# A change to a kernel

A Trainium2 kernel in raw Bass. Each change is traced through the code before it is run; then its result is given, and at the end why.

## The inputs

From the reference program:

~~~python
kernel_name = 'mk_decoder_preln_d4_seqx_r8_1f1ff6'
~~~

The reference program's inputs, by name, type and shape:

~~~text
x: float32 [8, 256, 128]
ctx_1024: float32 [8, 512, 128]
mask_BxSxS2_ik1: int32 [8, 256, 512]
mask_SxS2_ik0: int32 [256, 512]
L0_attn_wq: float32 [128, 1024]
L0_attn_wk_down: float32 [128, 64]
L0_attn_wv_down: float32 [128, 64]
L0_attn_wk_up: float32 [32, 128]
L0_attn_wv_up: float32 [32, 128]
L0_attn_wo: float32 [1024, 128]
L0_xattn_w_q: float32 [128, 128]
L0_xattn_w_k: float32 [128, 128]
L0_xattn_w_v: float32 [128, 128]
L0_xattn_w_o: float32 [128, 128]
L0_ffn_gate_w: float32 [16, 128]
L0_ffn_w1: float32 [16, 128, 512]
L0_ffn_w2: float32 [16, 512, 128]
L1_attn_Wq: float32 [8, 128, 16]
L1_attn_bq: float32 [8, 16]
L1_attn_Wk: float32 [8, 128, 16]
L1_attn_bk: float32 [8, 16]
L1_attn_Wv: float32 [8, 128, 16]
L1_attn_bv: float32 [8, 16]
L1_attn_Wc2q: float32 [8, 16, 8]
L1_attn_bc2q: float32 [8, 8]
L1_attn_Wo: float32 [128, 128]
L1_attn_bo: float32 [128]
L1_attn_g1: float32 [128]
L1_attn_beta1: float32 [128]
L1_attn_g2: float32 [128]
L1_attn_beta2: float32 [128]
L1_attn_W1: float32 [128, 512]
L1_attn_b1: float32 [512]
L1_attn_Wm: float32 [512, 8]
L1_attn_bm: float32 [8]
L1_attn_Wqo: float32 [8, 512]
L1_attn_bqo: float32 [512]
L1_attn_W2: float32 [512, 128]
L1_attn_b2: float32 [128]
L1_xattn_Wq: float32 [128, 128]
L1_xattn_bq: float32 [128]
L1_xattn_Wk: float32 [128, 128]
L1_xattn_bk: float32 [128]
L1_xattn_Wv: float32 [128, 128]
L1_xattn_bv: float32 [128]
L1_xattn_Wo: float32 [128, 128]
L1_xattn_bo: float32 [128]
L1_ffn_gate_query: float32 [16, 128]
L1_ffn_log_temp: float32 []
L1_ffn_w1: float32 [16, 128, 512]
L1_ffn_b1: float32 [16, 512]
L1_ffn_w2: float32 [16, 512, 128]
L1_ffn_b2: float32 [16, 128]
L2_attn_Wq: float32 [128, 1024]
L2_attn_Wkv: float32 [128, 512]
L2_attn_Wo: float32 [1024, 128]
L2_attn_bo: float32 [128]
L2_xattn_Wq: float32 [128, 128]
L2_xattn_bq: float32 [128]
L2_xattn_Wk: float32 [128, 128]
L2_xattn_bk: float32 [128]
L2_xattn_Wv: float32 [128, 128]
L2_xattn_bv: float32 [128]
L2_ffn_gate_w: float32 [8, 128]
L2_ffn_expert_gate: float32 [8, 352, 128]
L2_ffn_expert_up: float32 [8, 352, 128]
L2_ffn_expert_down: float32 [8, 128, 352]
L2_ffn_shared_gate: float32 [352, 128]
L2_ffn_shared_up: float32 [352, 128]
L2_ffn_shared_down: float32 [128, 352]
L3_attn_Wa: float32 [3072, 128]
L3_attn_Wout_w: float32 [128, 1024]
L3_attn_Wout_b: float32 [128]
L3_xattn_Wq: float32 [128, 128]
L3_xattn_bq: float32 [128]
L3_xattn_Wk: float32 [128, 128]
L3_xattn_bk: float32 [128]
L3_xattn_Wv: float32 [128, 128]
L3_xattn_bv: float32 [128]
L3_xattn_Wo: float32 [128, 128]
L3_xattn_bo: float32 [128]
L3_ffn_router_w: float32 [32, 128]
L3_ffn_router_b: float32 [32]
L3_ffn_weights1: float32 [32, 128, 32]
L3_ffn_bias1: float32 [32, 32]
L3_ffn_weights2: float32 [32, 32, 128]
L3_ffn_bias2: float32 [32, 128]
~~~

## The kernel

This version passes the check below. Parts that the changes do not touch are left out, as marked.

~~~python
import concourse.bass as bass
from concourse import mybir
from concourse.alu_op_type import AluOpType as ALU
from contextlib import ExitStack
import numpy as np
F32 = mybir.dt.float32
BF16 = mybir.dt.bfloat16
I32 = mybir.dt.int32
U32 = mybir.dt.uint32
ACT = mybir.ActivationFunctionType
AX = mybir.AxisListType.X
P = 128
B = 8
S = 256
QT = S // P
# ... lines 16 to 21 stand in the diff
MASKED = -1e30
class Step:
    def __init__(self, sem, per_pass):
        self.sem, self.per_pass = sem, per_pass
    def after(self, b, k):
        return b * self.per_pass + (k + 1)
def wait_step(eng, step, b, k):
    eng.wait_ge(step.sem, step.after(b, k))
class Semaphores:
    def __init__(self, nc, ctx, prefix):
        self.nc, self.ctx, self.prefix, self.used, self.steps = nc, ctx, prefix, [], []
    def __call__(self, name):
        self.used.append(self.ctx.enter_context(self.nc.semaphore(self.prefix + name)))
        return self.used[-1]
    def step(self, name, per_pass):
        self.steps.append(Step(self(name), per_pass))
        return self.steps[-1]
    def start(self, eng):
        for step in self.steps:
            eng.sem_inc(step.sem, 1)
# ... lines 42 to 54 left out
def attention(nc, x_sb, const, w, cfg):
    H, hd, nkeys = cfg["heads"], cfg["hd"], cfg["nkeys"]
    causal, cross, rope = cfg.get("causal"), cfg.get("cross"), cfg.get("rope")
    masked, latent = cfg.get("masked"), cfg.get("latent")
    mask_each = cfg.get("mask_each")
    masked = masked or mask_each
# ... lines 61 to 67 left out
    small = hd < 32
    gh = 4 if small else hpc
    groups = H // gh
    hpu = 1 if nkeys == KX else 2
    units = H // hpu
# ... lines 73 to 79 left out
    with ExitStack() as ctx:
        sb = lambda n, s, d=F32: ctx.enter_context(nc.sbuf_tensor(cfg["name"] + n, s, d))
        ps = lambda n, s, d=F32: ctx.enter_context(nc.psum_tensor(cfg["name"] + n, s, d))
        sem = Semaphores(nc, ctx, cfg["name"])
# ... lines 84 to 92 left out
        if latent:
            k_up = sb("k_up", [64, nkc, P])
            v_up = sb("v_up", [64, vcols])
            lat = sb("lat", [64, 2, S])
# ... lines 97 to 106 left out
        if mask_each:
            row_max = sb("row_max", [P, QT])
            some = sb("some", [P, QT])
            some_diag = sb("some_diag", [P, QT, P], BF16)
            some_row = sb("some_row", [P, S])
# ... lines 112 to 116 left out
        xT = sb("xT", [P, S])
        src = sb("src", [P, KX]) if cross else xT
        if small:
            whole = {"q": sb("q_whole", [P, S]), "k": sb("k_whole", [P, nkeys])}
            rest = {"q": sb("q_rest", [P, S]), "k": sb("k_rest", [P, nkeys])}
# ... lines 122 to 127 stand in the diff
            qm = sb("qm", [P, 2, H, S])
            kT = sb("kT", [P, 2, nkc, nkeys])
        v = sb("v", [P, 2, nkt, H, 32]) if small else sb("v", [P, 2, nkt, vcols])
# ... lines 131 to 145 stand in the diff
            items += [("some", 0, "act")]
# ... lines 147 to 150 left out
        else:
            for c in range(nqc):
# ... lines 153 to 182 stand in the diff
        qm_done = sem.step("qm_done", H)
        if small:
            q_split = sem.step("q_split", 4)
# ... lines 186 to 198 stand in the diff
        per_sum = 2 if small else 1
        sum_steps = sem.step("sum_steps", per_sum * groups)
        o_done = sem.step("o_done", groups)
        y_full = sem.step("y_full", 1)
        x_done = sem.step("x_done", QT * (2 if out_bias else 1))
# ... lines 204 to 211 left out
            loads += [(b_o[:], w["b_o"].broadcast_to([P, P]))]
# ... lines 213 to 260 stand in the diff
            eng.tensor_tensor(part[:, 0, :], x[:], zero, ALU.add).then_inc(steps.sem, 1)
            wait_step(eng, steps, b, 1)
            eng.tensor_tensor(r[:], x[:], part[:, 0, :], ALU.subtract).then_inc(steps.sem, 1)
            wait_step(eng, steps, b, 2)
            eng.tensor_tensor(part[:, 1, :], r[:], zero, ALU.add).then_inc(steps.sem, 1)
            wait_step(eng, steps, b, 3)
            eng.tensor_tensor(part[:, 2, :], r[:], part[:, 1, :], ALU.subtract).then_inc(steps.sem, 1)
        with nc.Block() as block:
            @block.sync
            def _(sp):
# ... lines 271 to 273 left out
                if masked and not mask_each:
                    sp.dma_start(mask_in[:, 0, :], w["mask_q"]).then_inc(mask_loaded, 16)
                    sp.wait_ge(mask_made, 1)
# ... lines 277 to 285 stand in the diff
                            wait_step(sp, mask_steps, b, 0)
                            sp.dma_start(mask_in[:], w["masks"][bass.ds(b, 1)].rearrange("a p m k -> p (a m) k")).then_inc(
                                masks_in.sem, 16)
                    if kind == "split":
                        wait_step(sp, q_split, b, 4)
                        sp.dma_start(q_dram[0:3].rearrange("i p k -> p i k"), parts["q"][:]).then_inc(q_stored.sem, 16)
                        sp.dma_start(q_dram[3:5].rearrange("i p k -> p i k"), parts["q"][:, 0:2, :]).then_inc(
# ... lines 293 to 308 stand in the diff
            def _(pool):
                pool.memset(m_rows[:], 0.0).then_inc(ready, 1)
                pool.memset(mparts[:], 0.0).then_inc(ready, 1)
                if small:
# ... lines 313 to 318 stand in the diff
                if rope:
                    pool.wait_ge(weights, nloads)
                def step(kind, k, b, par):
                    if kind == "ln":
                        wait_step(pool, ln_done, b, QT * 2 + 1)
# ... lines 324 to 337 stand in the diff
                            out = qm[r, par, cfg["pairs"][items[k][1]][j], :] if is_q else kT[r, par, items[k][1], :]
                            pool.tensor_tensor(out, turned[r, k % 2, 0, :], turned[r, k % 2, 1, :],
                                               ALU.add).then_inc((qm_done if is_q else k_turned).sem, 1)
                passes(pool, step)
            @block.vector
            def _(dve):
                dve.wait_ge(ready, n_ready)
# ... lines 345 to 353 left out
                def step(kind, k, b, par):
                    if kind == "ln":
# ... lines 356 to 360 left out
                            dve.bn_aggr(mean_var[:, t, :], stats[:, t, :]).then_inc(ln_done.sem, 1)
# ... lines 362 to 368 stand in the diff
                        if mask_each:
# ... lines 370 to 375 left out
                            dve.tensor_reduce(row_max[:], mask_q[:], AX, ALU.max).then_inc(mask_steps.sem, 1)
                            wait_step(dve, mask_steps, b, 3)
                            dve.tensor_scalar(some[:], row_max[:], 0.5 * MASKED_FINITE, None, ALU.is_gt).then_inc(mask_steps.sem, 1)
                            wait_step(dve, mask_steps, b, 4)
                            for t in range(QT):
# ... lines 381 to 400 stand in the diff
                            elif kind == "q":
                                wait_step(dve, k_turned, b, 0)
                            elif a >= 2:
                                wait_step(dve, k_turned, b, 2 * (a - 1))
# ... lines 405 to 411 stand in the diff
                                if not small:
                                    last = dve.tensor_tensor(v[:, par, t, :], bank[:, t * P:(t + 1) * P], b_v[:], ALU.add)
                                    continue
# ... lines 415 to 451 stand in the diff
                            dve.memset(fill[:], 0.0)
# ... lines 453 to 457 left out
                        wait_step(dve, sum_steps, b, per_sum * (g + 1))
# ... lines 459 to 465 stand in the diff
                                              outputs(groups, par)[:, 0, t * P:(t + 1) * P].rearrange("p (a k) -> p a k", a=1),
                                              ALU.add).then_inc(x_done.sem, 1)
                        if out_bias:
                            wait_step(dve, x_done, b, QT)
                            for t in range(QT):
                                dve.tensor_tensor(x_sb[:, bass.ds(b * QT + t, 1), :], x_sb[:, bass.ds(b * QT + t, 1), :],
                                                  b_o[:].rearrange("p (a k) -> p a k", a=1), ALU.add).then_inc(x_done.sem, 1)
                passes(dve, step)
            @block.scalar
# ... lines 475 to 500 stand in the diff
                            if hpc == 1:
                                last = act.activation(qm[:, par, a, :], bank[:, 0:S], ACT.Copy)
                            else:
# ... lines 504 to 510 stand in the diff
                            elif a == 0 and mask_each:
                                two_back(act, t_full, b)
# ... lines 513 to 530 stand in the diff
# ... lines 531 to 534 left out
# ... lines 535 to 540 stand in the diff
                pe.wait_ge(ready, n_ready)
# ... lines 542 to 544 left out
                def step(kind, k, b, par):
# ... lines 546 to 556 stand in the diff
                                last = pe.transpose(bank[:, t * P:(t + 1) * P], xn[:, t, :], const["ident"][:])
                        elif kind == "some":
                            wait_step(pe, mask_steps, b, mask_steps.per_pass)
                            for t in range(QT):
# ... lines 561 to 571 stand in the diff
                                last = pe.matmul(bank[:, S:2 * S], w_qr[:, a * P:(a + 1) * P], xT[:], start=True, stop=True)
                        elif kind == "k":
# ... lines 574 to 580 stand in the diff
# ... lines 581 to 583 left out
                        elif kind == "v":
                            width = min(BANK, vcols)
                            for j in range(BANK // width):
# ... lines 587 to 592 left out
                                else:
# ... lines 594 to 614 stand in the diff
                                seen_keys = P * (t + 1) if causal else nkeys
# ... lines 616 to 620 left out
# ... lines 621 to 631 stand in the diff
                            wait_step(pe, exp_done, b, 0)
                        for j in range(hpu):
                            h = u * hpu + j
                            for col, t, q0, nq in pieces:
# ... lines 636 to 645 stand in the diff
                                    last = pe.matmul(out[:, 0:P], const["ident_bf"][:], const["causal_k"][:], start=False,
                                                     stop=True, skip_group_check=True)
                        last.then_inc(t_full.sem, 1)
# ... lines 649 to 655 stand in the diff
                        for i, (col, t, q0, nq) in enumerate(pieces):
# ... lines 657 to 678 left out
                    if kind == "project":
                        wait_step(pe, o_done, b, groups)
# ... lines 681 to 689 left out
def normalize_all(nc, x_sb, xn, xT, const, name, to_dram=None):
    with ExitStack() as ctx:
        sb = lambda n, s, d=F32: ctx.enter_context(nc.sbuf_tensor(name + n, s, d))
        sem = Semaphores(nc, ctx, name)
# ... lines 694 to 740 left out
def ffn_argmax_experts(nc, x_sb, const, w, cfg):
# ... lines 742 to 746 left out
    with ExitStack() as ctx:
        sb = lambda n, s, d=F32: ctx.enter_context(nc.sbuf_tensor(cfg["name"] + n, s, d))
        sem = Semaphores(nc, ctx, cfg["name"])
        xn = sb("xn", [P, NT, P])
        xT = sb("xT", [P, NT * P])
# ... lines 752 to 766 left out
        ps = ctx.enter_context(nc.psum_tensor(cfg["name"] + "ps", [P, 8, BANK], F32))
# ... lines 768 to 772 left out
        t_full, x_done = sem.step("t_full", 1), sem.step("x_done", 1)
# ... lines 774 to 868 left out
def ffn_dense_experts(nc, x_sb, const, w, cfg):
# ... lines 870 to 874 left out
    with ExitStack() as ctx:
        sb = lambda n, s, d=F32: ctx.enter_context(nc.sbuf_tensor(cfg["name"] + n, s, d))
        sem = Semaphores(nc, ctx, cfg["name"])
        xn = sb("xn", [P, NT, P])
        xT = sb("xT", [P, NT * P])
# ... lines 880 to 896 left out
        ps = ctx.enter_context(nc.psum_tensor(cfg["name"] + "ps", [P, 8, BANK], F32))
# ... lines 898 to 905 left out
        t_full, x_done = sem.step("t_full", 1), sem.step("x_done", 1)
# ... lines 907 to 1040 left out
def ffn_capacity_experts(nc, x_sb, const, w, cfg):
# ... lines 1042 to 1046 left out
    PT = PLACES // P
    with ExitStack() as ctx:
        sb = lambda n, s, d=F32: ctx.enter_context(nc.sbuf_tensor(cfg["name"] + n, s, d))
        sem = Semaphores(nc, ctx, cfg["name"])
        xn = sb("xn", [P, NT, P])
        xT = sb("xT", [P, NT * P])
# ... lines 1053 to 1056 left out
        small = sb("small", [P, 6, NT])
# ... lines 1058 to 1063 left out
        zeros = sb("zeros", [P, PT, P])
# ... lines 1065 to 1068 left out
        back = sb("back", [P, NT, P])
        slot_dram = nc.dram_tensor(cfg["name"] + "slot_dram", (PLACES, P), F32, kind="Internal").ap()
        y_dram = nc.dram_tensor(cfg["name"] + "y_dram", (PLACES, P), F32, kind="Internal").ap()
        ps = ctx.enter_context(nc.psum_tensor(cfg["name"] + "ps", [P, 8, BANK], F32))
# ... lines 1073 to 1081 left out
        x_done = sem("x_done")
# ... lines 1083 to 1228 left out
        sb = lambda n, s, d=F32: ctx.enter_context(nc.sbuf_tensor(cfg["name"] + n, s, d))
        sem = Semaphores(nc, ctx, cfg["name"])
        xn = sb("xn", [P, NT, P])
        xT = sb("xT", [P, NT * P])
# ... lines 1233 to 1258 left out
        ps = ctx.enter_context(nc.psum_tensor(cfg["name"] + "ps", [P, 8, BANK], F32))
# ... lines 1260 to 1439 left out
def attention_fidelity(nc, x_sb, y_all, const, w, name):
    H, HD, NQ = 8, 16, 8
# ... lines 1442 to 1444 left out
        sb = lambda n, s, d=F32: ctx.enter_context(nc.sbuf_tensor(name + n, s, d))
        sem = Semaphores(nc, ctx, name)
# ... lines 1447 to 1454 left out
        xn, xT = sb("xn", [P, QT, P]), sb("xT", [P, S])
# ... lines 1456 to 1467 left out
        mx, negm = sb("mx", [P, H, QT]), sb("negm", [P, H, QT])
# ... lines 1469 to 1472 left out
        ps = ctx.enter_context(nc.psum_tensor(name + "ps", [P, 8, BANK], F32))
        loaded, ready = sem("loaded"), sem("ready")
        ln_done, ln_pool = sem.step("ln_done", 3 * QT + 1), sem.step("ln_pool", 1)
        made = sem.step("made", 6)
        copied = sem.step("copied", 6)
        v_out, c_steps, normed = sem.step("v_out", 1), sem.step("c_steps", 4), sem.step("normed", 1)
        masked = sem.step("masked", 2 * H)
# ... lines 1480 to 1485 left out
        sum_steps, o_done = sem.step("sum_steps", 4), sem.step("o_done", 2)
# ... lines 1487 to 1698 left out
def fidelity_tail(nc, x_sb, y_all, const, w, name):
    FF, NQ = 512, 8
# ... lines 1701 to 1703 left out
        sb = lambda n, s, d=F32: ctx.enter_context(nc.sbuf_tensor(name + n, s, d))
        sem = Semaphores(nc, ctx, name)
# ... lines 1706 to 1715 left out
        qmT, turns, whole = sb("qmT", [NQ, BANK]), sb("turns", [NQ, BANK]), sb("whole", [NQ, BANK])
        folded, neg = sb("folded", [NQ, BANK]), sb("neg", [NQ, BANK])
        tanh, cosine, qeT = sb("tanh", [NQ, BANK]), sb("cosine", [NQ, BANK]), sb("qeT", [NQ, BANK])
        quarter = sb("quarter", [NQ, 1])
        ffT = sb("ffT", [P, BANK])
        ps = ctx.enter_context(nc.psum_tensor(name + "ps", [P, 8, BANK], F32))
# ... lines 1722 to 1725 left out
        f_full, f_out, t_full, y_done = sem.step("f_full", 1), sem.step("f_out", 1), sem.step("t_full", 1), sem.step("y_done", 1)
# ... lines 1727 to 1820 left out
        sem = Semaphores(nc, ctx, name)
# ... lines 1822 to 1836 left out
    const = {n: ctx.enter_context(nc.sbuf_tensor("const_" + n, list(a.shape), BF16 if n in BF16_CONSTS else F32))
             for n, a in const_in.items()}
    with ExitStack() as own:
        sem = Semaphores(nc, own, "start_")
# ... lines 1841 to 1855 left out
def decoder(nc, x, out, const_in, layers):
    steps = {"L0f": ffn_capacity_experts, "L1f": ffn_choosing_experts, "L2f": ffn_dense_experts, "L3f": ffn_argmax_experts,
             "L1a": attention_fidelity_layer}
    with ExitStack() as ctx:
        x_sb = ctx.enter_context(nc.sbuf_tensor("x_sb", [P, NT, P], F32))
        const = load_constants(nc, ctx, x_sb, x, const_in)
# ... lines 1862 to 1867 left out
        with nc.semaphore("stored") as stored, nc.Block() as block:
# ... lines 1869 to 1941 left out
    order=[h for p in pairs for h in p]
    half=lambda a: np.concatenate([a[...,32:],a[...,:32]],-1)
# ... lines 1944 to 2004 left out
        return nc.dram_tensor(name, arrays[name].shape, mybir.dt.from_np(arrays[name].dtype), kind="ExternalInput").ap()
# ... lines 2006 to 2017 left out
~~~

## The check

Each version is built for the chip and then run in the instruction-level simulator with its race detector on. The run must end, and the outputs must be finite and agree with the reference within bounds. A version can fail by a data race, a semaphore race, a deadlock, NaN or inf, wrong values, a read of memory that it has not written, or a refusal by the build. The simulator fills memory that was never written with NaN and refuses most reads of bytes that still belong to an earlier tile. The race detector takes semaphore waits and drains, with what follows from them, as order. Queue order serves between TensorE's matmuls and transposes, except in the row-tile case below; on another engine it does not order a compute instruction's write after an earlier compute instruction's read, whatever the distance. It also counts as data races, when nothing orders them, two engines on one PSUM bank and 32-partition quadrant, reads included; two matmuls from different row tiles of one tiling mode into one bank and quadrant; and two Pool instructions in which different Q7 cores both read or both write the same 16 partitions, the cores being counted from each operand's start partition. A wait on an engine's compute instruction covers its earlier compute instructions. Most reads of SBUF or PSUM bytes last written under another tensor's name are refused, padding included.

## Change 1, to the kernel above

~~~diff
--- before.py
+++ after.py
@@ -16,6 +16,10 @@
 NT = B * QT
 KX = 512
 EPS = 1e-5
+QUARTER = 4
+MAX_ROW = 96
+M_LATER = 2
+M1_AT = 1
 RING = 8
 BANK = 512
 MASKED_FINITE = -1e9
@@ -122,6 +126,8 @@
             parts = {"q": sb("q_parts", [P, 3, S], BF16), "k": sb("k_parts", [P, 3, nkeys], BF16)}
             q_dram = nc.dram_tensor(cfg["name"] + "q_dram", [5, P, S], BF16)
             k_dram = nc.dram_tensor(cfg["name"] + "k_dram", [3, P, nkeys], BF16)
+            zeros = nc.dram_tensor(cfg["name"] + "zeros", [3, H, S], BF16)
+            m_dram = nc.dram_tensor(cfg["name"] + "m_dram", [2, 3, H, S], BF16)
             q_stack = sb("q_stack", [P, 2, H, S], BF16)
             k_stack = sb("k_stack", [P, 2, H, nkeys], BF16)
         else:
@@ -131,15 +137,16 @@
         mx = sb("mx", [P, QT, H])
         mrest = sb("mrest", [P, 2, QT, H])
         mparts = sb("mparts", [P, QT, 8, 16], BF16)
-        m_rows = sb("m_rows", [P, 2, S], BF16)
+        m_rows = sb("m_rows", [P, 2, 2, S], BF16)
         p_ring = sb("p_ring", [P, RING, 2 * BANK])
         sums = sb("sums", [P, 2, S])
         oT = sb("oT", [P, groups, S])
-        ps_ring = ps("ps_ring", [P, 2, BANK])
+        banks = 3 if small else 2
+        ps_ring = ps("ps_ring", [P, banks, BANK])
         ps_t = ps("ps_t", [P, 2, 2 * BANK])
-        ps_o = ps("ps_o", [P, 2, 2, S])
+        ps_o = ps("ps_o", [P, 4 - banks, 2, S])
         weights = sem("weights")
-        n_ready = 5 if small else 3
+        n_ready = 6 if small else 3
         ready = sem("ready")
         items = [("x", None, "act")]
         if mask_each:
@@ -153,30 +160,33 @@
                 items += [("q", c, "dve" if rope or mask_each else "act")]
         for c in range(nkc):
             items += [("k", c, "dve" if rope else "act")]
+        early = len(items) if small else 0
         vblk = max(1, nkt * vcols // BANK)
         for c in range(vblk):
             items += [("v", c, "dve" if qk_bias else "act")]
         first_s = len(items)
+        halves = 2 if H > 1 else 1
+        half_of = lambda h: h // (H // halves)
         for h in range(H):
             if hpu == 2:
                 items += [("s", (h, None), "dve")]
             else:
                 items += [("s", (h, 0), "dve"), ("s", (h, 1), "dve")]
-        items += [("m", None, "dve")]
-        n_act = sum(i[2] == "act" for i in items)
-        n_dve = sum(i[2] == "dve" for i in items)
-        ring_full = sem.step("ring_full", len(items))
-        act_took = sem.step("act_took", n_act)
-        dve_took = sem.step("dve_took", n_dve)
-        took = {"act": act_took, "dve": dve_took}
-        order = {}
-        seen = {"act": 0, "dve": 0}
-        for n, it in enumerate(items):
-            seen[it[2]] += 1
-            order[n] = seen[it[2]]
-        last_of = {}
-        for n, it in enumerate(items):
-            last_of[it[0]] = (it[2], order[n])
+            if (h + 1) % (H // halves) == 0:
+                items += [("m", half_of(h), "dve")]
+        stage = [0 if n < early else 2 if it[0] == "m" else 1 for n, it in enumerate(items)]
+        full = [sem.step(f"full_{st}_", max(1, stage.count(st))) for st in (0, 1, 2)]
+        took = {(who, st): sem.step(f"{who}_took_{st}_", max(1, sum(i[2] == who and stage[n] == st for n, i in enumerate(items))))
+                for who in ("act", "dve") for st in (0, 1, 2)}
+        def item(kind, which=0):
+            return [n for n, i in enumerate(items) if i[0] == kind][which]
+        def made(eng, b, n):
+            wait_step(eng, full[stage[n]], b, sum(stage[m] == stage[n] for m in range(n + 1)))
+        def taken(eng, b, n):
+            key = (items[n][2], stage[n])
+            wait_step(eng, took[key], b, sum((items[m][2], stage[m]) == key for m in range(n + 1)))
+        def took_sem(n):
+            return took[items[n][2], stage[n]].sem
         src_loaded = sem.step("src_loaded", 16)
         ln_done = sem.step("ln_done", 3 * QT + 1)
         ln_pool = sem.step("ln_pool", 1)
@@ -186,13 +196,15 @@
             k_split = sem.step("k_split", 4)
             q_stored = sem.step("q_stored", 32)
             k_stored = sem.step("k_stored", 16)
-            q_stacked = sem.step("q_stacked", 48)
-            k_stacked = sem.step("k_stacked", 48)
+            zeros_stored = sem("zeros_stored")
+            m_stored = [sem.step(f"m_stored_{j}_", 16) for j in range(halves)]
+            m_stacked = [sem.step(f"m_stacked_{j}_", 16) for j in range(halves)]
+            stacked = [sem.step(f"stacked_{j}_", 7 * 16) for j in range(H // QUARTER)]
         k_turned = sem.step("k_turned", 2 * nkc)
         v_added = sem.step("v_added", nkt)
         masks_in = sem.step("masks_in", 16)
         mask_steps = sem.step("mask_steps", 4 + QT)
-        m_steps = sem.step("m_steps", 5)
+        m_steps = sem.step("m_steps", 5 * halves)
         t_full = sem.step("t_full", units)
         exp_done = sem.step("exp_done", units)
         pv_done = sem.step("pv_done", groups)
@@ -213,48 +225,86 @@
         nloads = 16 * len(loads)
         mask_loaded = sem("mask_loaded")
         mask_made = sem("mask_made")
-        def ring(n, par):
-            return ps_ring[:, (par * len(items) + n) % 2, :]
         def outputs(g, par):
-            return ps_o[:, (par * (groups + 1) + g) % 2]
+            return ps_o[:, 0 if small else (par * (groups + 1) + g) % 2]
         def two_back(eng, step, b):
             if not (isinstance(b, int) and b == 0):
                 wait_step(eng, step, b - 1, 0)
-        front = [("ln", 0)]
+        ahead, front = [], []
+        (ahead if small else front).append(("ln", 0))
         for n, it in enumerate(items):
-            if n == first_s and small:
-                front.append(("split", 0))
+            if n == early and small:
+                ahead.append(("split", 0))
             if it[0] == "m":
-                front.append(("negate", 0))
-            front.append(("item", n))
-        rear, g = [], 0
-        for u in range(units + 3):
+                front.append(("negate", it[1]))
+            (ahead if n < early else front).append(("item", n))
+        m_first = front.index(("item", item("m")))
+        if halves == 2:
+            front.remove(("item", item("m", 1)))
+            front.insert(m_first + M_LATER, front.pop(m_first))
+        rear, g, unread = [], 0, []
+        for u in range(units + 4):
             if u < units:
                 rear.append(("scores", u))
             if u == 1:
                 rear.append(("project", 0))
+            if u == 2:
+                rear.append(("add", 0))
+            rear += [("outputs", k) for k in unread]
+            unread = []
             while g < groups and last_unit(g) + 2 <= u:
                 rear.append(("values", g))
+                unread.append(g)
                 g += 1
-        both = []
+        head = 10 if small else 0
+        both = [(kind, k, 1) for kind, k in front[:head]]
+        front = front[head:]
+        after_scores = {0: 0, 2: 1, 3: 2, 4: 3, 5: 4}
+        stack_after = {9: (0,), 10: (1,), 12: (2,), 15: (3,)}
         for i, (kind, k) in enumerate(rear):
-            both.append((kind, k, -1 if kind == "project" else 0))
+            both.append((kind, k, -1 if kind in ("project", "add") else 0))
+            if halves == 2 and i == M1_AT:
+                both.append(("item", item("m", 1), 0))
             places = max(1, len(rear) * 9 // 10)
             both += [(f[0], f[1], 1) for j, f in enumerate(front) if min(j * places // len(front), len(rear) - 1) == i]
+            if small and kind == "scores":
+                if k in after_scores:
+                    both.append(ahead[after_scores[k]] + (2,))
+                both += [("stack", j, 2) for j in stack_after.get(k, ())]
+        furthest = 2 if small else 1
+        rounds = (B - 1 - furthest) // 2
+        order = [(k, off) for kind, k, off in both if kind == "item"]
+        bank_of, before = {}, {}
+        for pos, (n, off) in enumerate(order):
+            bank_of[n] = pos % banks
+            earlier = [q for q in range(pos) if q % banks == pos % banks]
+            wrap = [q for q in range(len(order)) if q % banks == pos % banks]
+            if earlier:
+                before[n] = (order[earlier[-1]][0], off - order[earlier[-1]][1])
+            else:
+                before[n] = (order[wrap[-1]][0], off + 1 - order[wrap[-1]][1])
+        def previous(n, b):
+            last_n, back = before[n]
+            steps = 0
+            while isinstance(b, int) and not 0 <= b - back < B:
+                last_n, back = before[last_n][0], back + before[last_n][1]
+                steps += 1
+                if steps > 2 * len(items):
+                    return None, 0
+            return last_n, back
         def passes(eng, emit):
-            for kind, k in front:
-                emit(kind, k, 0, 0)
-            for kind, k, off in both:
-                if off >= 0:
-                    emit(kind, k, off, off)
-            with eng.Fori(0, (B - 2) // 2) as i:
+            def straight(seq):
+                for kind, k, off in both:
+                    if 0 <= seq + off < B:
+                        emit(kind, k, seq + off, (seq + off) % 2)
+            for seq in range(-furthest, 1):
+                straight(seq)
+            with eng.Fori(0, rounds) as i:
                 for c in (1, 2):
                     for kind, k, off in both:
                         emit(kind, k, i * 2 + (c + off), (c + off) % 2)
-            for kind, k, off in both:
-                if off <= 0:
-                    emit(kind, k, B - 1 + off, (B - 1 + off) % 2)
-            emit("project", 0, B - 1, (B - 1) % 2)
+            for seq in range(2 * rounds + 1, B + 1):
+                straight(seq)
         def split(eng, name, steps, b):
             x, r, part = whole[name], rest[name], parts[name]
             zero = const["zero"][:].broadcast_to(list(x.shape))
@@ -277,9 +327,10 @@
                     sp.dma_start(mask_in[:, 0, :], w["mask_k"]).then_inc(mask_loaded, 16)
                 if small:
                     sp.wait_ge(ready, n_ready)
+                    sp.dma_start(zeros[:], q_stack[MAX_ROW:MAX_ROW + 3, 0]).then_inc(zeros_stored, 16)
                 def step(kind, k, b, par):
                     if kind == "ln" and cross:
-                        wait_step(sp, took[last_of["v"][0]], b, 0)
+                        wait_step(sp, took[items[item("v")][2], 1], b, 0)
                         sp.dma_start(src[:], w["ctxT"][bass.ds(b, 1)].rearrange("a p k -> p (a k)")).then_inc(
                             src_loaded.sem, 16)
                         if mask_each:
@@ -293,16 +344,15 @@
                             q_stored.sem, 16)
                         wait_step(sp, k_split, b, 4)
                         sp.dma_start(k_dram[:].rearrange("i p k -> p i k"), parts["k"][:]).then_inc(k_stored.sem, 16)
-                        wait_step(sp, q_stored, b, 32)
-                        for a in range(3):
-                            sp.dma_start(q_stack[24 * a:24 * a + 24, par],
-                                         q_dram[a:a + 3].rearrange("i (d h) k -> (i d) h k", h=H)
-                                         ).then_inc(q_stacked.sem, 16)
-                        wait_step(sp, k_stored, b, 16)
-                        for a in range(3):
-                            sp.dma_start(k_stack[24 * a:24 * a + 24, par],
-                                         k_dram[:].rearrange("i (d h) k -> (i d) h k", h=H)
-                                         ).then_inc(k_stacked.sem, 16)
+                    if kind == "item" and small and items[k][0] == "m":
+                        half = items[k][1]
+                        heads = slice(H // halves * half, H // halves * (half + 1))
+                        taken(sp, b, k)
+                        sp.dma_start(m_dram[half].rearrange("i h k -> (i h) k"), m_rows[0:3 * H, half, 0]).then_inc(
+                            m_stored[half].sem, 16)
+                        wait_step(sp, m_stored[half], b, 16)
+                        sp.dma_start(q_stack[MAX_ROW:MAX_ROW + 3, par, heads], m_dram[half][:, heads]).then_inc(
+                            m_stacked[half].sem, 16)
                 if cross:
                     passes(sp, step)
             @block.gpsimd
@@ -313,6 +363,8 @@
                     pool.memset(v[:], 1.0).then_inc(ready, 1)
                     pool.memset(q_stack[:], 0.0).then_inc(ready, 1)
                     pool.memset(k_stack[:], 0.0).then_inc(ready, 1)
+                    pool.wait_ge(ready, 5)
+                    pool.memset(k_stack[MAX_ROW:], 1.0).then_inc(ready, 1)
                 else:
                     pool.memset(qm[:], 0.0).then_inc(ready, 1)
                 pool.wait_ge(ready, n_ready)
@@ -324,14 +376,14 @@
                         pool.tensor_tensor(rstd[:], mean_var[:, :, 1], const["minus_half"][:, 0:QT],
                                            ALU.pow).then_inc(ln_pool.sem, 1)
                     if kind == "split":
-                        wait_step(pool, act_took, b, order[[i[0] for i in items].index("k")])
-                        wait_step(pool, k_stored, b, 0)
-                        two_back(pool, t_full, b)
+                        taken(pool, b, item("k"))
+                        for quarter in stacked:
+                            wait_step(pool, quarter, b, 0)
                         split(pool, "k", k_split, b)
                     if kind == "item" and rope and items[k][0] in "qk":
                         if k == 1:
                             two_back(pool, t_full, b)
-                        wait_step(pool, dve_took, b, order[k])
+                        taken(pool, b, k)
                         for j in range(2):
                             r = slice(64 * j, 64 * j + 64)
                             is_q = items[k][0] == "q"
@@ -362,7 +414,7 @@
                         wait_step(dve, ln_done, b, 2 * QT)
                         dve.tensor_scalar(mean_var[:, :, 1], mean_var[:, :, 1], EPS, None, ALU.add).then_inc(ln_done.sem, 1)
                         wait_step(dve, ln_pool, b, 1)
-                        wait_step(dve, ring_full, b, 0)
+                        wait_step(dve, full[stage[0]], b, 0)
                         for t in range(QT):
                             dve.tensor_scalar(xn[:, t, :], x_sb[:, bass.ds(b * QT + t, 1), :], mean_var[:, t, 0:1],
                                               rstd[:, t:t + 1], ALU.subtract, ALU.mult).then_inc(ln_done.sem, 1)
@@ -381,20 +433,20 @@
                                 dve.tensor_scalar(some_diag[:, t, :], const["ident_bf"][:], some[:, t:t + 1], None,
                                                   ALU.mult).then_inc(mask_steps.sem, 1)
                     if kind == "split":
-                        wait_step(dve, act_took, b, order[[i[0] for i in items].index("q8")])
-                        wait_step(dve, q_stored, b, 0)
-                        two_back(dve, t_full, b)
+                        taken(dve, b, item("q8"))
+                        for quarter in stacked:
+                            wait_step(dve, quarter, b, 0)
                         split(dve, "q", q_split, b)
                     if kind == "item" and items[k][2] == "dve":
                         n, it = k, items[k]
                         kind, a = it[0], it[1]
-                        bank = ring(n, par)
-                        wait_step(dve, ring_full, b, n + 1)
+                        bank = ps_ring[:, bank_of[n], :]
+                        made(dve, b, n)
                         if kind == "q" and mask_each:
-                            wait_step(dve, act_took, b, 2)
+                            taken(dve, b, item("some"))
                             two_back(dve, t_full, b)
                             dve.scalar_tensor_tensor(qm[:, par, 0, :], bank[:, 0:S], b_q[:], some_row[:], ALU.add,
-                                                     ALU.mult).then_inc(dve_took.sem, 1)
+                                                     ALU.mult).then_inc(took_sem(n), 1)
                         elif kind in ("q", "k"):
                             if kind == "q" and a >= 2:
                                 wait_step(dve, qm_done, b, 2 * (a - 1))
@@ -405,7 +457,7 @@
                             else:
                                 wait_step(dve, qm_done, b, 2 * (nqc - 1 + a))
                             dve.tensor_tensor(turned[:, n % 2], bank.rearrange("p (a s) -> p a s", a=2), cos_sin[:],
-                                              ALU.mult).then_inc(dve_took.sem, 1)
+                                              ALU.mult).then_inc(took_sem(n), 1)
                         elif kind == "v":
                             two_back(dve, pv_done, b)
                             for t in range(nkt):
@@ -415,37 +467,45 @@
                                 last = dve.tensor_tensor(v[:, par, t, :, 0:hd],
                                                          bank[:, t * P:(t + 1) * P].rearrange("p (h d) -> p h d", h=H),
                                                          b_v[:].rearrange("p (h d) -> p h d", h=H), ALU.add)
-                            last.then_inc(dve_took.sem, 1)
+                            last.then_inc(took_sem(n), 1)
                         elif kind == "m":
-                            two_back(dve, t_full, b)
-                            dve.tensor_copy(m_rows[:, par, :], bank.bitcast(BF16)[:, 0:S]).then_inc(dve_took.sem, 1)
+                            if small:
+                                wait_step(dve, m_stored[a], b, 0)
+                            else:
+                                two_back(dve, t_full, b)
+                            dve.tensor_copy(m_rows[:, a, 0 if small else par, :], bank.bitcast(BF16)[:, 0:S]).then_inc(took_sem(n), 1)
                         else:
                             h, qt = a
                             if n <= first_s + 1:
                                 wait_step(dve, m_steps, b, 0)
                             if qt is not None:
-                                dve.tensor_reduce(mx[:, qt, h:h + 1], bank, AX, ALU.max).then_inc(dve_took.sem, 1)
+                                dve.tensor_reduce(mx[:, qt, h:h + 1], bank, AX, ALU.max).then_inc(took_sem(n), 1)
                             elif causal:
                                 dve.tensor_reduce(mx[:, 0, h:h + 1], bank[:, 0:P], AX, ALU.max)
                                 dve.tensor_reduce(mx[:, 1, h:h + 1], bank[:, S:2 * S], AX, ALU.max).then_inc(
-                                    dve_took.sem, 1)
+                                    took_sem(n), 1)
                             else:
                                 dve.tensor_reduce(mx[:, :, h], bank.rearrange("p (q k) -> p q k", q=QT), AX,
-                                                  ALU.max).then_inc(dve_took.sem, 1)
+                                                  ALU.max).then_inc(took_sem(n), 1)
                     if kind == "negate":
-                        wait_step(dve, dve_took, b, n_dve - 1)
-                        wait_step(dve, ring_full, b, 0)
-                        dve.tensor_scalar(mparts[:, :, 0, 0:H], mx[:], -1.0, None, ALU.mult).then_inc(m_steps.sem, 1)
-                        wait_step(dve, m_steps, b, 1)
-                        dve.scalar_tensor_tensor(mrest[:, 0], mx[:], -1.0, mparts[:, :, 0, 0:H], ALU.mult,
+                        half = k
+                        hs = slice(H // halves * half, H // halves * (half + 1))
+                        taken(dve, b, item("m", half) - 1)
+                        if half == 0:
+                            wait_step(dve, full[2], b, 0)
+                        else:
+                            made(dve, b, item("m", 0))
+                        dve.tensor_scalar(mparts[:, :, 0, hs], mx[:, :, hs], -1.0, None, ALU.mult).then_inc(m_steps.sem, 1)
+                        wait_step(dve, m_steps, b, 5 * half + 1)
+                        dve.scalar_tensor_tensor(mrest[:, 0, :, hs], mx[:, :, hs], -1.0, mparts[:, :, 0, hs], ALU.mult,
                                                  ALU.subtract).then_inc(m_steps.sem, 1)
-                        wait_step(dve, m_steps, b, 2)
-                        dve.tensor_copy(mparts[:, :, 1, 0:H], mrest[:, 0]).then_inc(m_steps.sem, 1)
-                        wait_step(dve, m_steps, b, 3)
-                        dve.tensor_tensor(mrest[:, 1], mrest[:, 0], mparts[:, :, 1, 0:H], ALU.subtract).then_inc(m_steps.sem, 1)
-                        wait_step(dve, m_steps, b, 4)
-                        dve.tensor_copy(mparts[:, :, 2, 0:H], mrest[:, 1]).then_inc(m_steps.sem, 1)
-                    if kind == "values":
+                        wait_step(dve, m_steps, b, 5 * half + 2)
+                        dve.tensor_copy(mparts[:, :, 1, hs], mrest[:, 0, :, hs]).then_inc(m_steps.sem, 1)
+                        wait_step(dve, m_steps, b, 5 * half + 3)
+                        dve.tensor_tensor(mrest[:, 1, :, hs], mrest[:, 0, :, hs], mparts[:, :, 1, hs], ALU.subtract).then_inc(m_steps.sem, 1)
+                        wait_step(dve, m_steps, b, 5 * half + 4)
+                        dve.tensor_copy(mparts[:, :, 2, hs], mrest[:, 1, :, hs]).then_inc(m_steps.sem, 1)
+                    if kind == "outputs":
                         g, o = k, outputs(k, par)
                         wait_step(dve, pv_done, b, g + 1)
                         if small:
@@ -459,7 +519,7 @@
                         if g == 0:
                             wait_step(dve, y_full, b, 0)
                         dve.tensor_tensor(oT[:, g, :], o[:, 0, :], sums[:, g % 2, :], ALU.mult).then_inc(o_done.sem, 1)
-                    if kind == "project":
+                    if kind == "add":
                         wait_step(dve, y_full, b, 1)
                         for t in range(QT):
                             dve.tensor_tensor(x_sb[:, bass.ds(b * QT + t, 1), :], x_sb[:, bass.ds(b * QT + t, 1), :],
@@ -475,26 +535,28 @@
             def _(act):
                 act.wait_ge(ready, n_ready)
                 act.wait_ge(weights, nloads)
+                if small:
+                    act.wait_ge(zeros_stored, 16)
                 def step(kind, k, b, par):
                     if kind == "item" and items[k][2] == "act":
                         n, it = k, items[k]
                         kind, a = it[0], it[1]
-                        bank = ring(n, par)
-                        wait_step(act, ring_full, b, n + 1)
+                        bank = ps_ring[:, bank_of[n], :]
+                        made(act, b, n)
                         if kind == "x":
-                            act.activation(xT[:], bank[:, 0:S], ACT.Copy).then_inc(act_took.sem, 1)
+                            act.activation(xT[:], bank[:, 0:S], ACT.Copy).then_inc(took_sem(n), 1)
                         elif kind == "some":
-                            act.activation(some_row[:], bank[:, 0:S], ACT.Copy).then_inc(act_took.sem, 1)
+                            act.activation(some_row[:], bank[:, 0:S], ACT.Copy).then_inc(took_sem(n), 1)
                         elif kind == "lat":
                             act.activation(lat[:], bank[0:64, :].rearrange("p (a s) -> p a s", a=2),
-                                           ACT.Copy).then_inc(act_took.sem, 1)
+                                           ACT.Copy).then_inc(took_sem(n), 1)
                         elif kind == "q8":
                             wait_step(act, q_split, b, 0)
                             if qk_bias:
                                 act.activation(whole["q"][:], bank[:, 0:S], ACT.Identity, bias=b_q[:]).then_inc(
-                                    act_took.sem, 1)
+                                    took_sem(n), 1)
                             else:
-                                act.activation(whole["q"][:], bank[:, 0:S], ACT.Copy).then_inc(act_took.sem, 1)
+                                act.activation(whole["q"][:], bank[:, 0:S], ACT.Copy).then_inc(took_sem(n), 1)
                         elif kind == "q":
                             if a == 0:
                                 two_back(act, t_full, b)
@@ -504,7 +566,7 @@
                                 for j in range(2):
                                     r = slice(64 * j, 64 * j + 64)
                                     last = act.activation(qm[r, par, cfg["pairs"][a][j], :], bank[r, 0:S], ACT.Copy)
-                            last.then_inc(act_took.sem, 1)
+                            last.then_inc(took_sem(n), 1)
                         elif kind == "k":
                             if small:
                                 wait_step(act, k_split, b, 0)
@@ -513,18 +575,18 @@
                             k_out = whole["k"][:] if small else kT[:, par, a, :]
                             if qk_bias:
                                 act.activation(k_out, bank[:, 0:nkeys], ACT.Identity, bias=b_k[:]).then_inc(
-                                    act_took.sem, 1)
+                                    took_sem(n), 1)
                             else:
-                                act.activation(k_out, bank[:, 0:nkeys], ACT.Copy).then_inc(act_took.sem, 1)
+                                act.activation(k_out, bank[:, 0:nkeys], ACT.Copy).then_inc(took_sem(n), 1)
                         elif kind == "v":
                             if a == 0:
                                 two_back(act, pv_done, b)
                             if small:
                                 act.activation(v[:, par, :, :, 0:hd], bank.rearrange("p (t h d) -> p t h d", t=nkt, h=H),
-                                               ACT.Copy).then_inc(act_took.sem, 1)
+                                               ACT.Copy).then_inc(took_sem(n), 1)
                             else:
                                 act.activation(v[:, par].rearrange("p t c -> p (t c)")[:, a * BANK:(a + 1) * BANK], bank,
-                                               ACT.Copy).then_inc(act_took.sem, 1)
+                                               ACT.Copy).then_inc(took_sem(n), 1)
                     if kind == "scores":
                         u = k
                         wait_step(act, t_full, b, u + 1)
@@ -535,6 +597,19 @@
                         pt = ps_t[:, u % 2, :].rearrange("p (h c) -> p h c", h=hpu)[:, :, 0:used]
                         pr = p_ring[:, u % RING, :].rearrange("p (h c) -> p h c", h=hpu)[:, :, 0:used]
                         act.activation(pr, pt, ACT.Exp, scale=scale).then_inc(exp_done.sem, 1)
+                    if kind == "stack":
+                        heads = slice(QUARTER * k, QUARTER * (k + 1))
+                        act.dma_start(q_stack[MAX_ROW:MAX_ROW + 3, par, heads], zeros[:, heads]).then_inc(stacked[k].sem, 16)
+                        wait_step(act, q_stored, b, 32)
+                        for a in range(3):
+                            act.dma_start(q_stack[24 * a:24 * a + 24, par, heads],
+                                          q_dram[a:a + 3].rearrange("i (d h) k -> (i d) h k", h=H)[:, heads]
+                                          ).then_inc(stacked[k].sem, 16)
+                        wait_step(act, k_stored, b, 16)
+                        for a in range(3):
+                            act.dma_start(k_stack[24 * a:24 * a + 24, par, heads],
+                                          k_dram[:].rearrange("i (d h) k -> (i d) h k", h=H)[:, heads]
+                                          ).then_inc(stacked[k].sem, 16)
                 passes(act, step)
             @block.tensor
             def _(pe):
@@ -546,11 +621,10 @@
                     if kind == "item":
                         n, it = k, items[k]
                         kind, a = it[0], it[1]
-                        if n >= 2:
-                            wait_step(pe, took[items[n - 2][2]], b, order[n - 2])
-                        else:
-                            wait_step(pe, dve_took, b, 0)
-                        bank = ring(n, par)
+                        last_n, back = previous(n, b)
+                        if last_n is not None:
+                            taken(pe, b - back, last_n)
+                        bank = ps_ring[:, bank_of[n], :]
                         if kind == "x":
                             wait_step(pe, ln_done, b, 3 * QT + 1)
                             for t in range(QT):
@@ -561,11 +635,11 @@
                                 last = pe.matmul(bank[:, t * P:(t + 1) * P], const["ones_bf"][:], some_diag[:, t, :],
                                                  start=True, stop=True)
                         elif kind == "lat":
-                            wait_step(pe, act_took, b, 1)
+                            taken(pe, b, item("x"))
                             pe.matmul(bank[0:64, 0:S], w_k[:], xT[:], start=True, stop=True)
                             last = pe.matmul(bank[0:64, S:2 * S], w_v[:], xT[:], start=True, stop=True)
                         elif kind in ("q", "q8"):
-                            wait_step(pe, act_took, b, 1)
+                            taken(pe, b, item("x"))
                             a = a or 0
                             last = pe.matmul(bank[:, 0:S], w_q[:, a * P:(a + 1) * P], xT[:], start=True, stop=True)
                             if rope:
@@ -574,7 +648,7 @@
                             if cross:
                                 wait_step(pe, src_loaded, b, 16)
                             if latent:
-                                wait_step(pe, act_took, b, 2)
+                                taken(pe, b, item("lat"))
                                 last = pe.matmul(bank[:, 0:S], k_up[:, a, :], lat[:, 0, :], start=True, stop=True)
                             else:
                                 last = pe.matmul(bank[:, 0:nkeys], w_k[:, a * P:(a + 1) * P], src[:], start=True, stop=True)
@@ -594,21 +668,21 @@
                                     last = pe.matmul(out, src[:, t * P:(t + 1) * P], w_v[:, c0:c0 + width], start=True,
                                                      stop=True)
                         elif kind == "m":
-                            wait_step(pe, m_steps, b, 5)
+                            wait_step(pe, m_steps, b, 5 * (a + 1))
                             for t in range(QT):
                                 last = pe.transpose(bank.bitcast(BF16)[:, t * P:(t + 1) * P],
                                                     mparts[:, t, :, :].rearrange("p a h -> p (a h)"), const["ident_bf"][:])
                         else:
                             h, qt = a
                             if n == first_s:
-                                if n_act:
-                                    wait_step(pe, act_took, b, n_act)
+                                late = [m for m in range(n) if items[m][2] == "act" and stage[m] == 1]
+                                if late:
+                                    taken(pe, b, late[-1])
                                 if rope:
                                     wait_step(pe, k_turned, b, 2 * nkc)
                                     wait_step(pe, qm_done, b, H)
-                            if small and n == first_s:
-                                wait_step(pe, k_stacked, b, 48)
-                                wait_step(pe, q_stacked, b, 48)
+                            if small and h % QUARTER == 0 and qt == 0:
+                                wait_step(pe, stacked[h // QUARTER], b, 7 * 16)
                             queries = q_stack[:, par, h, :] if small else qm[:, par, h, :]
                             keys = k_stack[:, par, h, :] if small else kT[:, par, cfg["kchunk"](h), :]
                             for t in ([qt] if qt is not None else range(QT)):
@@ -621,11 +695,15 @@
                                 if causal:
                                     last = pe.matmul(out[:, seen_keys - P:seen_keys], const["ident_bf"][:],
                                                      const["causal_q"][:], start=False, stop=True, skip_group_check=True)
-                        last.then_inc(ring_full.sem, 1)
+                        last.then_inc(full[stage[n]].sem, 1)
                     if kind == "scores":
                         u = k
-                        if u == 0:
-                            wait_step(pe, dve_took, b, n_dve)
+                        if u % (units // halves) == 0:
+                            half = u // (units // halves)
+                            if small:
+                                wait_step(pe, m_stacked[half], b, 16)
+                            else:
+                                taken(pe, b, item("m", half))
                         if u >= 2:
                             wait_step(pe, exp_done, b, u - 1)
                         else:
@@ -636,10 +714,12 @@
                                 out = ps_t[:, u % 2, j * hcols + col:j * hcols + col + nq]
                                 queries = q_stack[:, par, h, :] if small else qm[:, par, h, :]
                                 keys = k_stack[:, par, h, :] if small else kT[:, par, cfg["kchunk"](h), :]
-                                pe.matmul(out, keys[:, t * P:(t + 1) * P], queries[:, q0:q0 + nq], start=True, stop=False)
+                                last = pe.matmul(out, keys[:, t * P:(t + 1) * P], queries[:, q0:q0 + nq], start=True,
+                                          stop=small and not masked)
                                 diag = causal
-                                last = pe.matmul(out, const["max_rows"][:, h, :], m_rows[:, par, q0:q0 + nq], start=False,
-                                                 stop=not masked)
+                                if not small:
+                                    last = pe.matmul(out, const["max_rows"][:, h, :], m_rows[:, half_of(h), par, q0:q0 + nq],
+                                                     start=False, stop=not masked)
                                 if masked:
                                     last = pe.matmul(out, const["ident_bf"][:], mask_k[:, par if mask_each else 0, t, q0:q0 + nq], start=False, stop=True)
                                 if diag:
@@ -649,7 +729,9 @@
                     if kind == "values":
                         g = k
                         wait_step(pe, exp_done, b, last_unit(g) + 1)
-                        if g == 1:
+                        if small:
+                            wait_step(pe, x_done if g == 0 else o_done, b, g)
+                        elif g == 1:
                             wait_step(pe, x_done, b, 0)
                         else:
                             wait_step(pe, o_done, b, max(0, g - 1))
~~~

### Trace

1. Hunks in order.
- Constants are added: QUARTER 4, MAX_ROW 96, M_LATER 2, M1_AT 1.
- DRAM tensors `zeros` and `m_dram` appear, and `m_rows` gains a half index.
- The PSUM ring is 3 banks when small, and `ps_o` is 1.
- `n_ready` becomes 6.
- The maxima "m" item is made per half, and items get stages with their own full/took semaphores.
- `q_stacked`/`k_stacked` are replaced by four `stacked` steps, plus `m_stored` and `m_stacked`.
- The schedule gains "add", "outputs", "stack" and an offset of 2.
- `previous()` picks the bank's earlier item.
- SP stores and places max rows, Pool writes ones into `k_stack[96:]`, and DVE negates by halves.
- ACT issues the stack DMAs.
- PE folds the max into the main matmul when small.

2. Shapes of the small layer. `q_stack[24*a:24*a+24]` takes (i d) rows with i=3, so d=8 and H=16. `h % QUARTER == 0 and qt == 0` needs hpu=1, so nkeys=512 and units=16. With gh=4 there are 4 groups. The SP pass runs only under `if cross`, and nkeys=512 matches cross. PSUM is 3+4+1=8 banks when small and 2+4+2=8 otherwise. `m_rows` grows by 1 KiB per partition, which is small.

3. Are the added contraction rows defined? Pool memsets five tensors, waits for ready 5, then writes ones in partitions 96-127 of `k_stack`, giving 6. `q_stack` holds zeros in rows 72-127, rows 96-98 being replaced later. Rows 99-127 give 0×1. The `zeros` DRAM tensor is filled from `q_stack[96:99, 0]` after ready 6, and ACT waits for 16 before any read. The operands start at 0 or 96, which is legal. This is defined.

4. Is the max value right? The m transpose puts part i of head h at row 16i+h. `m_rows[0:48]` goes to `m_dram[half]` as (i h), and `[:, heads]` lands in rows 96-98 of the right heads. Summing three parts times 1 gives −max. For the "s" items those rows must still be zero: each stack writes them from `zeros`, and PE waits for 7*16=112, which matches 1+3+3 DMAs. The SP write for half 0 follows `taken(m0)`, after PE's "s" matmuls of heads 0-7. Other layers keep `max_rows`; stale columns of the other half are finite, `mparts` being memset, and meet other heads' rows.

5. Trips. Small has furthest=2 and rounds=(8-1-2)//2=2: seq -2,-1,0 straight, 1..4 in the loop, 5..8 straight. The loop's largest b is 6 and the smallest is 0. seq 8 gives project and add of b=7. Other layers have rounds=3, loop seq 1..6, then 7 and 8. Each b in 0..7 occurs once per entry.

6. Does `previous()` name the true last user? In one sequence, b'=b-(off-off_q); across the wrap, b'=b-(off+1-off_q). Banks are pos%3 in every sequence, and the wrap list uses the same residue. Skipped items are walked through only when b is an int; inside the loop all referenced b lie in 0..7. `taken` counts within (engine, stage). Stage 2 runs m0(b) in seq b-1, m1(b) in seq b after rear index 1, then m0(b+1). In the small layer m0 has front index 20, j=10, i=10*23//26=8, so it is later than m1. The counts are monotone.

7. Could `stack` (offset 2) overwrite `q_stack[par]` still read by scores of b-2, the same parity? Stack 0 follows ACT's scores 9, where ACT waited `t_full` for ten units; heads 0-3 are read. Stack 1 after 10 needs 4-7, stack 2 after 12 needs 8-11 (13 units done), stack 3 after 15 needs 12-15. All are covered, along with SP's earlier rows 96-98, since PE waited `m_stacked` before those scores.

8. The zeros DMA increments `stacked[k]` before the `q_stored` wait. Can it meet a wait meant for pass b-1? In seq b-2, PE waits on stacked[0] and [1] of b-1 in the ten head entries, on [2] at i=7 (head 8, j=8), and on [3] at i=15 (head 12, j=17: 391//26). ACT's scores 9, 10, 12 and 15 come later. In seq -1 there are no scores: ACT's `made(x)` of b=1 covers stacked[0] and [1], since PE issued those waits before x. Stack 0 then waits `q_stored(1)`, which follows DVE's split, itself after all four `stacked` of b=0. Closed.

9. Removed waits: split dropped `q_stored`, `k_stored` and `two_back`. The stack DMAs issue after `q_stored` and `k_stored`, so all quarters complete implies both stores and the DRAM reads completed. `m_rows` reuse is held by `m_stored[a]`. `m_dram` reuse follows PE's `m_stacked` wait of the former pass, then the transpose, then DVE's take.

10. The single `ps_o` bank: values 0 waits `x_done` b,0, and add(b-1) stands at u=2 before values at u=5. Values g waits `o_done` g; outputs g-1 stand one unit after values g-1. Project waits `o_done` 4. PE writes never meet DVE reads. With two banks and at most two groups per unit, values 3 waits `o_done` 2, whose outputs 0 and 1 come first.

11. negate: half 0 waits `full[2]` b,0, so m1(b-1) has been read. Half 1 waits `made(m0)`, since m0 reads all of `mparts`. `mx` reuse waits for 10 `m_steps`.

12. Does scores wait for something issued later? In small, u=8 needs m1, issued after scores 1. SP reaches m1(b) before ln and split of that sequence. Elsewhere u=units/2 needs m1 after scores 1: units=4 gives u=2, safe. Two units would block and one unit with two halves would divide by zero, but the head counts stand in left-out lines. The `a >= 2` waits on rope chunks point to many heads, and H=1 takes the single half. No printed line gives a bad count.

13. `src` reload: SP ln(b+1) waits for v's take of b, issued at the head of the same sequence; k(b) was earlier. xT and xn are held by the stage 0 full counts. Closed.

14. Forecast: no fault found. The riskiest access is the stack DMA into the parity scores still use, closed by ACT's `wait_step(act, t_full, b, u + 1)` before each stack. The remaining doubt is the unseen head counts of other layers.

Verdict before the run: it passes the check (chance of passing: 80 in 100).

### Result

The version deadlocked.

~~~text
DeadlockException: Deadlock detected!
simulate(): machine quiescent with 11 timeline(s) still parked — deadlock:
  Core 0: PE waits for SP, SP waits for DVE, DVE waits for PE.
  The program has branches, so an instruction said to be still to come may never run.
  Core 0: PE is stuck at I-10672 (Matmult, kernel.py:654): L1x_src_loaded (Sem119) is 17 and must be >= 33. SP I-8307 (DMACopy, kernel.py:334) would add 16, but SP is stuck at it; 4 more instructions would add to it.
  Core 0: SP is stuck at I-8307 (DMACopy, kernel.py:334): L1x_dve_took_1_ (Sem121) is 18 and must be >= 34. DVE I-8694 (TensorReduce, kernel.py:482) would add 1, but DVE is stuck at it; 180 more instructions would add to it.
  Core 0: DVE is stuck at I-8694 (TensorReduce, kernel.py:482): L1x_full_1_ (Sem127) is 18 and must be >= 19. PE I-10675 (Matmult, kernel.py:691) would add 1, but comes 2 instructions after I-10672, where PE is stuck; 180 more instructions would add to it.
  Core 0: ACT is stuck at I-10012 (EventSemaphore, just before kernel.py:577): L1x_full_0_ (Sem128) is 6 and must be >= 7. PE I-10672 (Matmult, kernel.py:654) would add 1, but PE is stuck at it; 12 more instructions would add to it.
  Core 0: PL is stuck at I-8485 (EventSemaphore, just before kernel.py:311): L1x_act_took_0_ (Sem125) is 6 and must be >= 7. ACT I-10013 (Activati
~~~

## Trying a fix

SP is stuck at kernel.py:334 because `L1x_dve_took_1_` is 18 and must reach 34. With start count 1 and 33 takes per pass (v and 32 "s" items), 34 means that all of pass 0 is taken. The changed line `wait_step(sp, took[items[item("v")][2], 1], b, 0)` asks this for b=1. The new schedule issues `ln` at offset 2, after scores 0, while pass 0's "s" items continue beside it. PE stops at k(1), since `L1x_src_loaded` is 17, not 33; DVE needs PE's next "s" (`L1x_full_1_` 18, not 19). ACT waits on PE, and the cut PL line on ACT. A repair must wait only for the last reader of `src`, the final v of b-1. Moving `ln` would undo the prefetch.

~~~diff
--- before.py
+++ after.py
@@ -331,5 +331,8 @@
                 def step(kind, k, b, par):
                     if kind == "ln" and cross:
-                        wait_step(sp, took[items[item("v")][2], 1], b, 0)
+                        if isinstance(b, int) and b == 0:
+                            wait_step(sp, took[items[item("v", -1)][2], 1], b, 0)
+                        else:
+                            taken(sp, b - 1, item("v", -1))
                         sp.dma_start(src[:], w["ctxT"][bass.ds(b, 1)].rearrange("a p k -> p (a k)")).then_inc(
                             src_loaded.sem, 16)
~~~

v(b-1) stands in the ten head entries before `ln` of b, so SP waits for 2 in pass 1 instead of 34 and can load `src`. PE issued k and v of b-1 before that take, so both reads are covered. Pass 0 keeps its start wait, and no negative count arises. Later "s" increments follow v's on the same engine. No memory is added. The remaining risk is a later race or deadlock hidden behind this early stop. Chance of passing: 77 in 100.

The patched version passed the check.

The run confirms that the narrowed wait ends the deadlock and that nothing hidden behind it fails the check; the patched version was not run on a chip. It cures the fault: `ln` stays at offset 2, and no overlap or part of the change is given up. The pass 0 branch orders no earlier read of `src`. The printed code shows no other place to mend.

## Why change 1 failed

`Step.after` decides the case: k=0 asks for every increment of the passes before b, whatever was meant. The old kernel was safe because ln and all items shared offset 1, so pass b-1's items came before ln(b). v is the last reader of `src`, after k. A chip would hang too (not run). The Trainium skill's page "Debugging Trainium Hangs" names unsatisfiable semaphore waits as a cause.

The trace in hindsight. Step 13 failed. It said "SP ln(b+1) waits for v's take of b" and closed. That took the wait by its subject, not its number: with k=0 the wait also asks for all the "s" takes of that pass. The printed `took` dictionary, `stage` and `Step.after` show it.

Step 8 had placed head 8 at i=7. Setting k(1) beside it, through `after_scores = {0: 0, 2: 1, 3: 2, 4: 3, 5: 4}`, puts k(1) at rear index 6, before head 8, and the cycle is visible.

Step 12 asked the right question, whether something waits for an item issued later, but only for scores; SP's ln and PE's k were not asked. Its sentence that SP reaches m1(b) before ln of that sequence is false: `after_scores` puts ln after scores 0 (index 0), while m1 is appended at `M1_AT = 1`, so SP reaches ln first and only split comes after m1.

The front and rear positions in steps 6 and 8 recount correctly. The doubt in step 14 about other layers' head counts pointed away from the fault, which is in the small cross layer.

To carry over. When a change moves part of a pass further ahead or regroups items onto shared semaphores, compute each kept wait's target under the new per-pass count, and check that all the increments it needs come before the waiter's dependents in every engine's new order.
